# A change to a kernel

A Trainium2 kernel in raw Bass. Each change is traced through the code before it is run; then its result is given, and at the end why.

## The inputs

From the reference program:

~~~python
kernel_name = 'mk_audio_tower_d1_tok_audfeat256_r4_f00f58'
~~~

The reference program's inputs, by name, type and shape:

~~~text
x: float32 [8, 4, 750]
L0_tok_W1: float32 [64, 4]
L0_tok_b1: float32 [64]
L0_tok_W2: float32 [64, 64]
L0_tok_b2: float32 [64]
L0_tok_W3: float32 [64, 4]
L0_tok_b3: float32 [64]
L0_tok_W4: float32 [64, 64]
L0_tok_b4: float32 [64]
L0_attn_wqv_w: float32 [1536, 64]
L0_attn_wqv_b: float32 [1536]
L0_attn_wk: float32 [8, 64]
L0_attn_fanin_w: float32 [64, 64]
L0_attn_fanin_b: float32 [64]
L0_ffn_Wg: float32 [8, 64]
L0_ffn_bg: float32 [8]
L0_ffn_W1: float32 [8, 256, 64]
L0_ffn_b1: float32 [8, 256]
L0_ffn_W2: float32 [8, 64, 256]
L0_ffn_b2: float32 [8, 64]
~~~

## The kernel

This version passes the check below. Parts that the changes do not touch are left out, as marked.

~~~python
import concourse.bass as bass
from concourse import mybir
from contextlib import ExitStack
F32 = mybir.dt.float32
BF16 = mybir.dt.bfloat16
ALU = mybir.AluOpType
ACT = mybir.ActivationFunctionType
AX = mybir.AxisListType
B, DIMS, L, D = 8, 4, 750, 64
TOK = B * L
ROUNDS = 8
HALF = L // 2
CH = 125
NC = TOK // CH
NH = 8
HP = NH // 2
NE, HID = 8, 256
EPS = 1e-5
HALF_NH = NH // 2
QUADS = 8
QUARTER = HALF - HALF // 2
NT = -(-QUARTER // QUADS)
LQUADS = QUARTER - QUADS * (NT - 1)
PART = D // 2
COLS = 2 * QUARTER
GROUP = 6
NG = NT // GROUP
# ... lines 28 to 36 left out
EC = 500
# ... lines 38 to 40 left out
NLOADS = 1 + 4 + 16 + 8 * HALF_NH + 4 * HALF_NH
NPARTS = 1 + 2 * HALF_NH
NQS, NVS = HALF_NH, 3
VCH = 120
# ... lines 45 to 53 left out
def quads(t):
    return LQUADS if t == NT - 1 else QUADS
# ... lines 56 to 67 left out
STEPS = first_step(NT)
TURN = -(-STEPS // RING) * RING
class Attention:
    def __init__(self, ctx, sbuf, semaphore):
        self.qx = [sbuf(ctx, f"qx{k}", [128, 2, HALF_NH, L]) for k in range(2)]
        self.xs = [sbuf(ctx, f"xs{k}", [128, 2, 2, QUARTER]) for k in range(2)]
        self.ksum = sbuf(ctx, "ksum", [128, L], BF16)
        self.vb = [sbuf(ctx, f"vb{k}", [128, NT, D]) for k in range(2)]
        self.vf = [sbuf(ctx, f"vf{k}", [128, NBLK, D]) for k in range(2)]
        self.ex = [sbuf(ctx, f"ex{k}", [128, 32 * NBLK]) for k in range(2)]
        self.exts = sbuf(ctx, "exts", [128, 2, NBLK, 4, GROUP, QUADS])
        self.ext = [self.exts[:, k, :, :, :, :] for k in range(2)]
        self.pair_in = [semaphore(ctx, f"pair_in{k}") for k in range(2)]
        self.xs_stored = semaphore(ctx, "xs_stored")
        self.h_stored = semaphore(ctx, "h_stored")
        self.ks_stored = semaphore(ctx, "ks_stored")
        self.q_stored = [semaphore(ctx, f"q_stored{k}") for k in range(NQS)]
        self.v_stored = [semaphore(ctx, f"v_stored{k}") for k in range(NVS)]
    def flat_ext(self, k, lo, hi):
        return self.exts[lo:hi, k, :, :, :, :].rearrange("p k h t r -> p (k h t r)")
# ... lines 88 to 94 stand in the diff
                    p0 = 32 * (2 * h + a)
                    queue.dma_start(self.xs[g][p0:p0 + 32, 0, :, 0:QUARTER - a],
                                    scratch_x[64 * h:64 * h + 64, bass.ds(b, 1), QUARTER * a:QUARTER * a + QUARTER - a]
                                    .rearrange("(k w) o c -> w k (o c)", k=2)).then_inc(into, 16)
            for part_w in range(2):
                for dup in range(4):
                    for k in range(2):
                        row = 64 * k + PART * part_w
                        queue.dma_start(self.qx[g][32 * dup:32 * dup + 32, part_w, k:HALF_NH:2, :],
                                        scratch_qk[bass.ds(n * 2, 2), row:row + PART, :]
                                        .rearrange("o p c -> p o c")).then_inc(into, 16)
        elif part <= HALF_NH:
            j = part - 1
            head = HALF_NH * g + j
            cols = slice(NH * D + head * D, NH * D + head * D + D)
            for h in range(2):
                for a in range(2):
                    row = b * HALF + h * TC + QUARTER * a
                    p0 = 32 * j + QUADS * (2 * h + a)
                    queue.dma_start(self.vb[g][p0:p0 + QUADS, 0:NT - 1, :],
                                    scratch_v[bass.ds(row, QUADS * (NT - 1)), cols]
                                    .rearrange("(t p) d -> p t d", p=QUADS)).then_inc(into, 16)
                    queue.dma_start(self.vb[g][p0:p0 + LQUADS - a, NT - 1, :],
                                    scratch_v[bass.ds(row + QUADS * (NT - 1), LQUADS - a), cols]).then_inc(into, 16)
        else:
            j = part - 1 - HALF_NH
            head = HALF_NH * g + j
            cols = slice(head * D, head * D + D)
            for h in range(2):
                row = b * HALF + h * TC
                queue.dma_start(self.vf[g][32 * j:32 * j + 32, h * HBLK:(h + 1) * HBLK - 1, :],
                                scratch_v[bass.ds(row, 32 * (HBLK - 1)), cols]
                                .rearrange("(t p) d -> p t d", p=32)).then_inc(into, 16)
                queue.dma_start(self.vf[g][32 * j:32 * j + LBLK, (h + 1) * HBLK - 1, :],
                                scratch_v[bass.ds(row + 32 * (HBLK - 1), LBLK), cols]).then_inc(into, 16)
def build(nc, A, out):
    scratch_qk = nc.dram_tensor("scratch_qk", (B * HP, 128, L), F32, kind="Internal").ap()
    scratch_h = nc.dram_tensor("scratch_h", (128, TC), F32, kind="Internal").ap()
    scratch_ks = nc.dram_tensor("scratch_ks", (2 * NH * 3, TOK), BF16, kind="Internal").ap()
    scratch_x = nc.dram_tensor("scratch_x", (128, B, HALF), F32, kind="Internal").ap()
    scratch_v = nc.dram_tensor("scratch_v", (TOK, 2 * NH * D), F32, kind="Internal").ap()
    whole = ExitStack()
    with whole:
        def sbuf(ctx, name, shape, dt=F32):
            return ctx.enter_context(nc.sbuf_tensor(name, shape, dt))
        def psum(ctx, name, shape):
            return ctx.enter_context(nc.psum_tensor(name, shape, F32))
        def semaphore(ctx, name):
            return ctx.enter_context(nc.semaphore(name))
# ... lines 144 to 150 stand in the diff
            phase_attend(nc, sbuf, psum, semaphore, at, oacc, window, ratio, select, scratch_x, scratch_qk, scratch_ks, scratch_v)
        phase_feed(nc, A, out, sbuf, psum, semaphore, scratch_h, oacc)
def phase_tokens(nc, A, sbuf, psum, semaphore, at, oacc, window, ratio, select, scratch_h, scratch_x, scratch_qk, scratch_ks, scratch_v):
    with ExitStack() as ctx:
        w1b = sbuf(ctx, "w1b", [128, 2, 128])
# ... lines 156 to 162 stand in the diff
        w32 = sbuf(ctx, "w32", [128, 3 * NH * D])
        bq = sbuf(ctx, "bq", [128, HP])
        bqw = sbuf(ctx, "bqw", [128, HP])
        bv = sbuf(ctx, "bv", [128, 2 * NH * D])
        wkc = sbuf(ctx, "wkc", [128, HP])
        wkd = sbuf(ctx, "wkd", [128, 2 * NH])
        wka = sbuf(ctx, "wka", [128, 2 * NH])
        wks = sbuf(ctx, "wks", [128, HP])
        wkr = sbuf(ctx, "wkr", [128, HP])
        wqr = sbuf(ctx, "wqr", [128, HP, 2, D])
        signs = sbuf(ctx, "signs", [128, HP, 2, 2 * NH])
        weights = semaphore(ctx, "weights")
        signs_made = semaphore(ctx, "signs_made")
        with ExitStack() as inner:
# ... lines 177 to 180 left out
            ps = [psum(inner, f"ps{k}", [128, 2, 512]) for k in range(4)]
# ... lines 182 to 193 left out
            with nc.Block() as block:
                @block.sync
                def _(sp):
                    sp.dma_start(x10[:, :, :], A["x10"].rearrange("k (b l) -> k b l", b=B // 2)).then_inc(loaded, 16)
                    sp.dma_start(w1b[:, :, :], A["w1b"].rearrange("k (s m) -> k s m", s=2)).then_inc(loaded, 16)
                    sp.dma_start(w2d[:, :], A["w2d"]).then_inc(loaded, 16)
                    sp.dma_start(w4d[:, :], A["w4d"]).then_inc(loaded, 16)
                    sp.dma_start(w3b[:, :], A["w3b"]).then_inc(loaded, 16)
                    sp.dma_start(x7[:, :], A["x7"]).then_inc(loaded, 16)
                    sp.dma_start(w32[:, :], A["wqv"]).then_inc(weights, 16)
# ... lines 204 to 210 stand in the diff
                    sp.dma_start(ident[:, :], A["ident"]).then_inc(weights, 16)
                    sp.wait_ge(weights, 16 * NWB)
                @block.gpsimd
                def _(pool):
                    pool.memset(state[:, :, 0:1], 0.0).then_inc(zeroed, 1)
                    pool.memset(last[:, :, 1:2], 0.0).then_inc(zeroed, 1)
                    pool.memset(last[:, :, L:L + 1], 0.0).then_inc(zeroed, 1)
                    pool.memset(signs[:, :, :, :], 0.0).then_inc(cleared, 1)
                    pool.memset(window[:, :, :, :], 0.0).then_inc(cleared, 1)
                @block.tensor
                def _(pe):
                    pe.wait_ge(loaded, 16 * NLOAD)
                    pe.wait_ge(zeroed, 3)
                    def into(b, h, lo=0, hi=128):
                        return ps[b % 4][lo:hi, h, 0:HALF]
                    def from_input(t, p):
# ... lines 227 to 229 left out
                        for b in (2 * p, 2 * p + 1):
                            for h in range(2):
                                lo = 32 * (2 * (b % 2) + h)
                                mm = pe.matmul(into(b, h), w1b[lo:lo + 10, (t + 1) % 2 * (b % 2), :],
                                               x10[lo:lo + 10, p, :], start=True, stop=(t == 0))
                            if t == 0:
                                mm.then_inc(summed, 1)
                    def from_state(t, p):
                        pe.wait_ge(kept_act, t * 4 - 3 + p)
                        pe.wait_ge(kept_vec, t * 4 - 3 + p)
                        for turn in range(2):
                            for b in (2 * p, 2 * p + 1):
                                for lo in (0, 64):
                                    h = turn ^ (lo // 64)
                                    to = lo if b % 2 == 0 else 64 - lo
                                    mm = pe.matmul(into(b, h, to, to + 64), w2d[lo:lo + 64, :],
                                                   state[lo:lo + 64, b, h * HALF:(h + 1) * HALF],
                                                   start=False, stop=True)
                                if turn == 1:
                                    mm.then_inc(summed, 1)
# ... lines 250 to 265 left out
                    for b in range(B):
                        for h in range(2):
                            mm = pe.matmul(ps[b // 2][64 * h:64 * h + 64, b % 2, 0:HALF], w3b[:, :],
                                           x7[:, b * L + h * HALF:b * L + (h + 1) * HALF], start=False, stop=True)
                        mm.then_inc(mixed, 1)
                def two(buf, lo, p0=0, p1=128):
                    return lambda b: buf[p0:p1, b, lo:lo + L].rearrange("p (h c) -> p h c", h=2)
# ... lines 273 to 291 left out
                def _(vec):
# ... lines 293 to 303 left out
                        for b in range(1, B, 2):
                            vec.wait_ge(summed, t * B + b + 1)
                            vec.tensor_scalar(two(state, 1)(b), ps[b % 4][:, :, 0:HALF], 0.0, None,
                                              ALU.max).then_inc(kept_vec, 1)
                    for b in range(1, B, 2):
                        vec.wait_ge(summed, (ROUNDS - 1) * B + b + 1)
                        vec.tensor_scalar(two(last, 2, 0, 64)(b), ps[b % 4][0:64, :, 0:HALF], 0.0, None, ALU.max)
                        vec.tensor_scalar(reversed_half(last, b), ps[b % 4][64:128, :, 0:HALF], 0.0, None,
# ... lines 312 to 318 stand in the diff
                    link(vec.tensor_tensor(wka[:, :], wka[:, :], wkd[:, :], ALU.max))
                    vec.tensor_tensor(wkr[:, :], wkc[:, :], wks[:, :], ALU.mult)
                    link(vec.tensor_scalar(wka[:, :], wka[:, :], TINY, None, ALU.max))
                    for a in range(2):
                        diag = signs[:, :, a, :]
                        for p in range(HP):
                            for k in range(4):
                                head, lo = 2 * p + k // 2, PART * k
                                at_k = 2 * HALF_NH * (head // HALF_NH) + HALF_NH * (k % 2) + head % HALF_NH
                                vec.tensor_copy(diag[lo:lo + PART, p, at_k:at_k + 1], wks[lo:lo + PART, p:p + 1])
# ... lines 329 to 332 left out
                    vec.tensor_tensor(ratio[:, :], ratio[:, :], wka[:, 0:NH], ALU.mult)
                    link(vec.tensor_scalar(wkr[:, :], wkr[:, :], TINY, None, ALU.max))
                    link(vec.reciprocal(wkr[:, :], wkr[:, :]))
                    link(vec.tensor_tensor(wkr[:, :], wkr[:, :], wks[:, :], ALU.mult))
                    vec.tensor_tensor(bqw[:, :], bq[:, :], wkr[:, :], ALU.mult).then_inc(signs_made, 1)
# ... lines 338 to 341 left out
        with ExitStack() as inner:
# ... lines 343 to 359 left out
            pq = psum(inner, "pq", [128, 2, 512])
            pv = [psum(inner, f"pv{k}", [128, 2, 512]) for k in range(2)]
            px = psum(inner, "px", [128, 512])
            py = psum(inner, "py", [128, 512])
# ... lines 364 to 377 left out
            part = semaphore(inner, "part")
# ... lines 379 to 388 left out
            def queries_of(k):
                c = (k * VCH + VCH - 1) // EC
                lo, hi = c * EC // HALF * HP, (c + 1) * EC // HALF * HP
                mine = [i for i in range(NVC) if (i * VCH + VCH - 1) // EC == c]
                at_k = k - mine[0]
                return range(lo + at_k * (hi - lo) // len(mine), lo + (at_k + 1) * (hi - lo) // len(mine))
            def bank(c):
# ... lines 396 to 398 left out
            rows_ks = scratch_ks.rearrange("(h k) (b a t) -> k a h b t", k=3, b=B, a=2)
            with nc.Block() as block:
# ... lines 401 to 420 left out
                def _(pe):
                    def mean(c):
                        if c:
                            pe.wait_ge(x_made, c)
                        pe.matmul(px[:, 0:EC], avg[:, :], ht[:, cols(c)], start=True, stop=True).then_inc(mean_sum, 1)
                    def var(c):
                        pe.wait_ge(sq_made, c + 1)
                        for k in range(SUB):
                            cc = c * SUB + k
                            mm = pe.matmul(py[0:CH, 2 * k:2 * k + 2], sq[:, cc * CH:(cc + 1) * CH], hsum[:, :], start=True, stop=True)
                        mm.then_inc(var_sum, 1)
                    def spread(c):
                        pe.wait_ge(rstd_made, c + 1)
                        for k in range(SUB):
                            for h in range(2):
                                mm = pe.matmul(px[64 * h:64 * h + 64, k * CH:(k + 1) * CH],
                                               rstd[:, SUB * c + k, h:h + 1].to_broadcast([CH, D]),
                                               ident[0:CH, 0:CH], start=True, stop=True)
                        mm.then_inc(spread_made, 1)
                    def sums(c):
# ... lines 441 to 445 left out
                        pe.matmul(bank(c)[0:4 * NH, 0:EC], wqs[:, :, :].rearrange("p a h -> p (a h)"), xt[:, cols(c)],
# ... lines 447 to 452 left out
                    def q(n):
# ... lines 454 to 457 left out
                        for h in range(2):
                            mm = pe.matmul(pq[:, h, 0:HALF], w32[64 * h:64 * h + 64, p * 128:(p + 1) * 128],
                                           xt[64 * h:64 * h + 64, b * HALF:(b + 1) * HALF], start=True, stop=True)
                        mm.then_inc(q_sum, 1)
                    def v(k):
                        pe.wait_ge(x_made, -(-(k + 1) * VCH // EC))
                        for f in range(2):
                            if k:
                                pe.wait_ge(v_made, 2 * k - 1 + f)
                            for h in range(2):
                                mm = pe.matmul(pv[f][0:VCH, h, :], xt[64 * h:64 * h + 64, k * VCH:(k + 1) * VCH],
                                               w32[64 * h:64 * h + 64, (1 + f) * 512:(2 + f) * 512], start=True, stop=True)
                            mm.then_inc(v_sum, 1)
# ... lines 471 to 476 left out
                    for p in range(HP):
                        mm = pe.matmul(pq[0:4 * NH, 1, 0:1], signs[:, p, :, :].rearrange("p a h -> p (a h)"), bq[:, p:p + 1],
                                       start=(p == 0), stop=(p == HP - 1))
                    mm.then_inc(signed, 1)
# ... lines 481 to 490 left out
                def _(pool):
                    pool.memset(eps[:, :], EPS).then_inc(eps_set, 1)
                    pool.tensor_copy(hsum[:, 0:1], avg[:, 0:1]).then_inc(eps_set, 1)
                    pool.tensor_copy(hsum[:, 1:2], avg[:, 127:128]).then_inc(eps_set, 1)
                    pool.memset(wqs[:, :, :], 0.0).then_inc(zero_set, 1)
                    pool.memset(at.ksum[:, :], 0.0)
                    pool.memset(at.xs[0][:, :, :, :], 0.0)
                    pool.memset(at.vb[0][:, NT - 1, :], 0.0)
# ... lines 499 to 520 left out
                def _(act):
# ... lines 522 to 528 left out
                    def sums(c):
                        act.wait_ge(ks_sum, c + 1)
                        act.activation(ks32[:, cols(c)], bank(c)[0:4 * NH, 0:EC], ACT.Identity, bias=bqs[:, :]).then_inc(ks_kept, 1)
# ... lines 532 to 550 left out
                    def first_pair(part):
# ... lines 552 to 559 left out
                        at.load_part(part, act, 0, 0, 0, scratch_x, scratch_qk, scratch_ks, scratch_v)
# ... lines 561 to 578 left out
                def _(vec):
# ... lines 580 to 585 left out
                    def normal(c):
                        vec.wait_ge(spread_made, c + 1)
                        vec.tensor_tensor(xt[:, cols(c)], cen[:, cols(c)], px[:, 0:EC], ALU.mult).then_inc(x_made, 1)
# ... lines 589 to 606 left out
def phase_attend(nc, sbuf, psum, semaphore, at, oacc, window, ratio, select, scratch_x, scratch_qk, scratch_ks, scratch_v):
    with ExitStack() as ctx:
        ring = sbuf(ctx, "ring", [128, RING, HALF_NH, L])
        qx, xs, ksum, vb, vf, ex, ext = at.qx, at.xs, at.ksum, at.vb, at.vf, at.ex, at.ext
        pair_in = at.pair_in
        zsum = sbuf(ctx, "zsum", [128, 2])
        rz = sbuf(ctx, "rz", [128, 2])
        kx = sbuf(ctx, "kx", [128, 2, NT])
# ... lines 615 to 621 stand in the diff
        kx_made = semaphore(ctx, "kx_made")
        made_vec = semaphore(ctx, "made_vec")
# ... lines 624 to 630 stand in the diff
        a_made = semaphore(ctx, "a_made")
        ext_made = semaphore(ctx, "ext_made")
        group_done = semaphore(ctx, "group_done")
        o_kept = semaphore(ctx, "o_kept")
        NPAIR = 2 * B
# ... lines 636 to 642 stand in the diff
            return len(steps(t))
        def merges_before(t):
            return sum(merged(u) for u in range(t))
        def due(place, i, t):
            return i == min(place, rows(t) - 1)
        def flat(buf):
            return buf.rearrange("p j c -> p (j c)")
        with nc.Block() as block:
# ... lines 651 to 657 stand in the diff
                    sp.wait_ge(at.q_stored[k], 16 * len(range(k, B * HP, NQS)))
                for k in range(NVS):
                    sp.wait_ge(at.v_stored[k], 16 * len(range(k, NVC, NVS)))
                sp.wait_ge(at.h_stored, 16)
                def load(n, b, g):
                    sp.wait_ge(group_done, n * NG + 1)
                    sp.sem_inc(turn_c, 1)
                    for part in range(NPARTS):
                        at.load_part(part, sp, n, b, g, scratch_x, scratch_qk, scratch_ks, scratch_v)
# ... lines 667 to 671 left out
                sp.sem_inc(pair_in[0], 16 * NLOADS)
            @block.tensor
            def _(pe):
                def back(T, g, t, b):
                    pe.wait_ge(a_made, T + 3)
                    if t == 0:
                        pe.wait_ge(o_kept, b * 2 + (g + 1))
                    for u in range(4):
                        h, w0 = u // 2, 32 * (u % 2)
                        pe.matmul(acc[g][32 * u:32 * u + 32, 0:COLS], vb[g][:, t, w0:w0 + 32],
                                  ex[t % 2][:, h * HPAD:h * HPAD + COLS],
                                  start=(t == 0), stop=False, skip_group_check=True)
                def forward(T, g, q, part, parts):
                    if part == 0:
                        pe.wait_ge(ext_made, T + 2)
                    lo = q * GROUP * QUADS
                    cols = min(GROUP * QUADS, QUARTER - lo)
                    buf = ext[(NG * g + q) % 2]
                    for k in range(part * NBLK // parts, (part + 1) * NBLK // parts):
                        for u in range(4):
                            h, w0 = u // 2, 32 * (u % 2)
                            mm = pe.matmul(acc[g][32 * u:32 * u + 32, 0:COLS].rearrange("p (a c) -> p a c", a=2)[:, :, lo:lo + cols],
                                           vf[g][:, k, w0:w0 + 32],
                                           buf[:, k, 2 * h:2 * h + 2, :, :].rearrange("p a t r -> p a (t r)")[:, :, 0:cols],
                                           start=False, stop=(q == NG - 1 and k == NBLK - 1), skip_group_check=True)
                    if part == parts - 1:
# ... lines 698 to 710 stand in the diff
                    mm.then_inc(sums_made, 1)
# ... lines 712 to 720 stand in the diff
                        if scalar_step(quad, part):
                            pe.wait_ge(made_act, n * NA + made_before(t, i + 1, True))
                        else:
                            pe.wait_ge(made_vec, n * NV + made_before(t, i + 1, False))
                        slot = (first_step(t) + i) % RING
                        for h in range(2):
                            for j in range(HALF_NH):
                                mm = pe.matmul(bank[32 * j:32 * j + 32, h, 0:HALF],
                                               window[:, min(part, 1), HALF_NH * g + j, QUADS - 1 - quad:QUADS + 31 - quad],
                                               ring[:, slot, j, h * HALF:(h + 1) * HALF],
                                               start=False, stop=(i == rows(t) - 1), skip_group_check=True)
                        mm.then_inc(ring_free, 1 if t < NT - 1 or i < rows(t) - 1 else 1 + TURN - STEPS)
                        if i == BACK_AT:
                            if t >= 2:
                                back(T - 2, g, t - 2, b)
                            else:
                                back(T - 2, 1 - g, NT - 2 + t, b)
                        if i == FORWARD_AT and t % GROUP:
                            if t >= GROUP:
                                forward(n * NT + (t // GROUP * GROUP - 1), g, t // GROUP - 1, t % GROUP - 1, GROUP - 1)
                            else:
                                forward(n * NT - 1, 1 - g, NG - 1, t % GROUP - 1, GROUP - 1)
                pe.matmul(acc[1][:, 0:HALF], zero[:, 0:128], zero[:, 0:HALF], start=True, stop=False, skip_group_check=True)
                pe.matmul(acc[1][:, HALF:COLS], zero[:, 0:128], zero[:, 0:COLS - HALF], start=True, stop=False, skip_group_check=True)
                for h in range(2):
                    mm = pe.matmul(sc[1][:, h, 0:HALF], zero[:, 0:128], zero[:, 0:HALF], start=True, stop=True)
                mm.then_inc(ring_free, RING)
                sums(0, 0)
                with pe.Fori(0, B) as b:
                    for g in range(2):
                        for t in range(NT):
                            tile(b * 2 + g, g, t, b)
                back(NPAIR * NT - 2, 1, NT - 2, B)
                back(NPAIR * NT - 1, 1, NT - 1, B)
                forward(NPAIR * NT - 1, 1, NG - 1, 0, 1)
            @block.scalar
            def _(act):
                def finish(g, t, done):
                    par = t % 2
                    act.wait_ge(ring_free, done)
                    act.activation(ex[par][:, :].rearrange("p (h c) -> p h c", h=2)[:, :, 0:HALF], sc[par][:, :, 0:HALF],
                                   ACT.Exp, scale=-2.0 / D ** 0.5, bias=kx[:, g, t:t + 1],
                                   accum_out=zsum[:, par:par + 1]).then_inc(ex_made, 1)
                def pair(b, g):
# ... lines 765 to 768 left out
                    for t in range(NT):
                        for i, (quad, part) in enumerate(steps(t)):
                            k = first_step(t) + i
                            c = QUADS * t + quad
                            if scalar_step(quad, part):
                                act.wait_ge(ring_free, n * TURN + (k + 1))
                                act.activation(flat(ring[:, k % RING, :, :]), flat(qx[g][:, part, :, :]), ACT.Abs,
                                               bias=xs[g][:, 1, part, c:c + 1], scale=0.5).then_inc(made_act, 1)
                            if due(EXP_AT, i, t):
                                if t == 0:
                                    act.wait_ge(kx_made, n + 2)
                                if t:
# ... lines 781 to 786 stand in the diff
                act.wait_ge(ring_free, NPAIR * TURN + RING)
                finish(1, NT - 1, NPAIR * TURN + RING)
            @block.vector
# ... lines 790 to 800 stand in the diff
                    for j in range(HALF_NH):
                        vec.tensor_scalar(ring[:, slot, j, :], qx[g][:, 0, j, :], xs[g][:, 0, 0, c:c + 1],
                                          ratio[:, HALF_NH * g + j:HALF_NH * g + j + 1], ALU.max, ALU.mult).then_inc(low_made, 1)
                    vec.wait_ge(low_made, n * (HALF_NH * NM) + HALF_NH * (merges_before(t) + 1))
                    vec.scalar_tensor_tensor(flat(ring[:, slot, :, :]), flat(qx[g][:, 1, :, :]), xs[g][:, 0, 1, c:c + 1],
                                             flat(ring[:, slot, :, :]), ALU.max, ALU.add).then_inc(made_vec, 1)
                def add_one(T, par):
                    vec.wait_ge(ex_made, T + 3)
                    vec.tensor_scalar(rz[:, par:par + 1], zsum[:, par:par + 1], 1.0, None, ALU.add).then_inc(z_made, 1)
                def invert(T, par):
                    vec.wait_ge(z_made, T + 2)
                    vec.reciprocal(rz[:, par:par + 1], rz[:, par:par + 1]).then_inc(rz_made, 1)
                def scale(T, par):
                    vec.wait_ge(rz_made, T + 2)
                    vec.tensor_scalar(ex[par][:, :], ex[par][:, :], rz[:, par:par + 1], None,
                                      ALU.mult).then_inc(a_made, 1)
                def turn(T, n, g, t):
                    vec.wait_ge(a_made, T + 3)
# ... lines 819 to 821 left out
                    if t == NT - 1 and g == 1:
# ... lines 823 to 834 left out
                def pair(b, g):
# ... lines 836 to 838 left out
                    for t in range(NT):
                        T = n * NT + (t - 1)
                        par = (t + 1) % 2
                        for i, (quad, part) in enumerate(steps(t)):
                            k = first_step(t) + i
                            c = QUADS * t + quad
                            if not scalar_step(quad, part):
                                vec.wait_ge(ring_free, n * TURN + (k + 1))
                            if part == 2:
                                both(n, g, t)
                            elif not scalar_step(quad, part):
                                vec.tensor_scalar(flat(ring[:, k % RING, :, :]), flat(qx[g][:, part, :, :]),
                                                  xs[g][:, 0, part, c:c + 1], xs[g][:, 1, part, c:c + 1],
# ... lines 852 to 864 stand in the diff
                                scale(T, par)
                            if due(EXT_AT, i, t):
                                if t:
                                    turn(T, n, g, t - 1)
                                else:
                                    turn(T, n, 1 - g, NT - 1)
                            if t == GROUP and due(KEEP_AT, i, t):
# ... lines 872 to 878 stand in the diff
                T = NPAIR * NT - 1
                add_one(T, 1)
                invert(T, 1)
                scale(T, 1)
                turn(T, NPAIR, 1, NT - 1)
                keep(NPAIR, 1, B)
def phase_feed(nc, A, out, sbuf, psum, semaphore, scratch_h, oacc):
    with ExitStack() as ctx:
# ... lines 887 to 894 left out
        w2t = sbuf(ctx, "w2t", [128, NE, 2, D])
# ... lines 896 to 898 left out
        ident = sbuf(ctx, "ident_d", [128, 128])
        fant = sbuf(ctx, "fant", [128, 128])
        fbc = sbuf(ctx, "fbc", [128, 1])
        avg = sbuf(ctx, "avg_d", [128, 128])
# ... lines 903 to 916 left out
        part = [sbuf(ctx, f"part{k}", [128, EC]) for k in range(2)]
        acc = [sbuf(ctx, f"sum{k}", [128, EC]) for k in range(2)]
        res = [sbuf(ctx, f"res{k}", [CH, SUB, 2, D]) for k in range(2)]
        pu = [psum(ctx, f"pu{k}", [128, 2, 512]) for k in range(2)]
        pd = psum(ctx, "pd", [128, 512])
        pc = psum(ctx, "pc", [128, 512])
        px = psum(ctx, "px_d", [128, 512])
        py = psum(ctx, "py_d", [128, 512])
# ... lines 925 to 969 left out
        with nc.Block() as block:
            @block.sync
            def _(sp):
                sp.dma_start(fant[:, :], A["fant"]).then_inc(w_first, 16)
                sp.dma_start(avg[:, :], A["avg"]).then_inc(w_first, 16)
                sp.dma_start(fbc[:, :], A["fbc"]).then_inc(w_first, 16)
                sp.dma_start(hx[:, :], scratch_h).then_inc(h_in, 16)
                sp.dma_start(ident[:, :], A["ident"]).then_inc(w_gate, 16)
                sp.dma_start(wgt[:, :], A["wgt"]).then_inc(w_gate, 16)
                sp.dma_start(bg[:, :], A["bg"].partition_broadcast(CH)).then_inc(w_gate, 16)
                sp.dma_start(first_of[:, :], A["first"].partition_broadcast(CH)).then_inc(w_gate, 16)
                sp.dma_start(w1t[:, :], A["w1t"]).then_inc(w_up, 16)
                sp.dma_start(b1c[:, :], A["b1c"]).then_inc(w_up, 16)
                sp.dma_start(pick32[:, :, :].rearrange("p e m -> p (e m)"), A["pick"]).then_inc(w_down, 16)
                sp.dma_start(w2t[:, :, :, :].rearrange("p e h d -> p (e h d)"), A["w2t"]).then_inc(w_down, 16)
                sp.dma_start(b2c[:, :], A["b2c"]).then_inc(w_down, 16)
# ... lines 986 to 993 left out
            def _(pool):
# ... lines 995 to 997 left out
                pool.tensor_copy(hsum[:, 0:1], avg[:, 0:1]).then_inc(eps_set, 1)
                pool.tensor_copy(hsum[:, 1:2], avg[:, 127:128]).then_inc(eps_set, 1)
# ... lines 1000 to 1002 left out
            def _(pe):
# ... lines 1004 to 1008 left out
                def mean(c):
                    pe.wait_ge(h_made, c + 1)
                    pe.matmul(px[:, 0:EC], avg[:, :], h2[:, cols(c)], start=True, stop=True).then_inc(mean_sum, 1)
                def var(c):
# ... lines 1013 to 1015 left out
                    for k in range(SUB):
                        mm = pe.matmul(py[0:CH, 2 * k:2 * k + 2], sq[:, k * CH:(k + 1) * CH], hsum[:, :], start=True, stop=True)
                    mm.then_inc(var_sum, 1)
                def spread(c):
                    pe.wait_ge(rstd_made, c + 1)
                    for k in range(SUB):
                        for h in range(2):
                            mm = pe.matmul(px[64 * h:64 * h + 64, k * CH:(k + 1) * CH],
                                           rstd[:, k, h:h + 1].to_broadcast([CH, D]), ident[0:CH, 0:CH], start=True, stop=True)
                    mm.then_inc(spread_made, 1)
                def gates(c):
                    pe.wait_ge(x_made, c + 1)
                    for k in range(SUB):
                        mm = pe.matmul(py[0:CH, 2 * NE * k:2 * NE * (k + 1)], xt[:, c * EC + k * CH:c * EC + (k + 1) * CH],
                                       wgt[:, :], start=True, stop=True)
                    mm.then_inc(gate_sum, 1)
                def turn_shares(c):
                    pe.wait_ge(combined, c + 1)
                    for k in range(SUB):
                        mm = pe.transpose(py[0:2 * NE, k * CH:(k + 1) * CH],
                                          comb[:, k, :, :].rearrange("p a e -> p (a e)"), ident[0:CH, 0:CH])
                    mm.then_inc(c_turned, 1)
                def turns(c):
# ... lines 1039 to 1041 left out
                    for s in range(SUB):
                        mm = pe.transpose(py[0:CH, s * 128:(s + 1) * 128], acc[c % 2][:, s * CH:(s + 1) * CH], ident[:, :])
                    mm.then_inc(y_turned, 1)
                def ups(n):
                    c, e = n // NE, n % NE
                    pe.wait_ge(x_made, c + 1)
                    for u in range(2):
# ... lines 1049 to 1051 left out
                        for h in range(2):
                            mm = pe.matmul(pu[u][:, h, 0:EC], w1t[64 * h:64 * h + 64, m:m + 128],
                                           xt[64 * h:64 * h + 64, cols(c)], start=True, stop=True)
                        mm.then_inc(up, 1)
# ... lines 1056 to 1061 left out
                def downs(n):
# ... lines 1063 to 1066 left out
                    for u in range(2):
                        for h in range(2):
                            mm = pe.matmul(pd[64 * h:64 * h + 64, 0:EC], w2t[:, e, u, :], hid[n % 2][:, u, h, :],
                                           start=(u == 0), stop=(u == 1))
                    mm.then_inc(down, 1)
# ... lines 1072 to 1177 left out
            def _(vec):
# ... lines 1179 to 1184 left out
                def gated(c):
                    vec.wait_ge(sg_made, c + 1)
                    vec.tensor_tensor(sg[:, cols(c)], flat[:, cols(c)], sg[:, cols(c)], ALU.mult).then_inc(g_made, 1)
# ... lines 1188 to 1197 left out
                def normal(c):
                    vec.wait_ge(spread_made, c + 1)
                    vec.tensor_tensor(xt[:, cols(c)], cen[:, :], px[:, 0:EC], ALU.mult).then_inc(x_made, 1)
                def rows(buf):
                    return buf[:, :, :, :].rearrange("p c a e -> p (c a) e")
                def each(buf):
                    return buf[:, :].unsqueeze(2).to_broadcast([CH, 2 * SUB, NE])
                def first_largest(scores, top, onehot, scratch):
                    link(vec.reduce_max(top[:, :], rows(scores), axis=AX.X))
                    link(vec.tensor_tensor(rows(scratch), rows(scores), each(top), ALU.is_equal))
                    link(vec.tensor_tensor(rows(scratch), rows(scratch),
                                           first_of[:, :].unsqueeze(1).to_broadcast([CH, 2 * SUB, NE]), ALU.mult))
                    link(vec.reduce_max(gpick[:, :], rows(scratch), axis=AX.X))
                    link(vec.tensor_tensor(rows(onehot), rows(scratch), each(gpick), ALU.is_equal))
                def choose(c):
                    vec.wait_ge(gate_sum, c + 1)
                    link(vec.tensor_tensor(rows(gs), py[0:CH, 0:2 * SUB * NE].rearrange("p (c e) -> p c e", e=NE),
                                           bg[:, :].unsqueeze(1).to_broadcast([CH, 2 * SUB, NE]), ALU.add))
                    first_largest(gs, gtop, ga, gc)
                    vec.tensor_tensor(rows(gex), rows(gs), each(gtop), ALU.subtract).then_inc(shifted, 1)
                    link(vec.scalar_tensor_tensor(rows(gs), rows(ga), LOW, rows(gs), ALU.mult, ALU.add))
                    first_largest(gs, gnext, gb, gc)
                    link(vec.tensor_tensor(rows(ga), rows(ga), rows(gb), ALU.add))
                    vec.wait_ge(gexp, c + 1)
                    link(vec.tensor_tensor(rows(gex), rows(gex), rows(ga), ALU.mult))
                    link(vec.reduce_sum(gnext[:, :], rows(gex), axis=AX.X))
                    link(vec.reciprocal(gnext[:, :], gnext[:, :]))
                    vec.tensor_tensor(rows(comb), rows(gex), each(gnext), ALU.mult).then_inc(combined, 1)
# ... lines 1226 to 1232 left out
                def add(n):
# ... lines 1234 to 1238 left out
                    vec.scalar_tensor_tensor(part[n % 2][:, :], pd[:, 0:EC], b2c[:, e:e + 1], cb[n % 2][:, :],
                                             ALU.add, ALU.mult).then_inc(c_used, 1)
# ... lines 1241 to 1281 left out
def arrange(inputs):
    import numpy as np
    g = {k: np.asarray(v) for k, v in inputs.items()}
    f = np.float32
    xf = g["x"].transpose(1, 0, 2).reshape(DIMS, TOK)
    xr = g["x"][:, :, ::-1].transpose(1, 0, 2).reshape(DIMS, TOK)
    ones = np.ones((3, TOK), f)
    z4 = np.zeros((DIMS, D), f)
    w1, w2, w3, w4 = (g[f"L0_tok_W{k}"].T for k in (1, 2, 3, 4))
    b1, b2, b3, b4 = (g[f"L0_tok_b{k}"][None, :] for k in (1, 2, 3, 4))
    straight = np.concatenate([np.concatenate([w1, z4], 1), np.concatenate([z4, w1], 1),
                               np.concatenate([b1, b1], 1), np.concatenate([b2, b2], 1)])
    both = np.concatenate([xf, xr, ones[0:2]])
    x10, w1b = np.zeros((128, B // 2, HALF), f), np.zeros((128, 2, 128), f)
    for k in range(4):
        w1b[32 * k:32 * k + 10, 0] = straight
        w1b[32 * k:32 * k + 10, 1] = np.roll(straight, D, axis=1)
# ... lines 1299 to 1310 stand in the diff
        half = slice(D * h, D * h + D)
        avg[half, half] = 1.0 / D
        fant[half, half] = g["L0_attn_fanin_w"].T
        wgt[half, NE * h:NE * h + NE] = g["L0_ffn_Wg"].T
        for e in range(NE):
            for k in range(3):
                pick[32 * k + NE * h + e, e, half] = 1.0
    wq = w[0:NH * D].reshape(HP, 128, D).transpose(1, 0, 2)
    W1, W2 = g["L0_ffn_W1"], g["L0_ffn_W2"]
    return {
# ... lines 1321 to 1327 stand in the diff
        "fant": fant, "fbc": np.concatenate([g["L0_attn_fanin_b"]] * 2)[:, None],
        "wgt": wgt, "bg": g["L0_ffn_bg"],
        "first": np.arange(NE, 0, -1).astype(f), "pick": pick.reshape(128, NE * 128),
        "w1t": np.concatenate([W1.transpose(2, 0, 1).reshape(D, NE * HID)] * 2),
        "b1c": g["L0_ffn_b1"].reshape(2 * NE, 128).T,
        "w2t": W2.reshape(NE, D, 2, 128).transpose(3, 0, 2, 1).reshape(128, NE * 2 * D),
        "b2c": np.concatenate([g["L0_ffn_b2"].T] * 2),
    }
def kernel(**inputs):
    import numpy as np
# ... lines 1338 to 1341 left out
    for name, a in arrange(inputs).items():
        a = np.ascontiguousarray(a)
        arrays[f"in_{name}"] = a
        aps[name] = nc.dram_tensor(f"in_{name}", a.shape, F32, kind="ExternalInput").ap()
    out = nc.dram_tensor("out_h", (B, L, D), F32, kind="ExternalOutput").ap()
# ... lines 1347 to 1349 left out
~~~

## The check

Each version is built for the chip and then run in the instruction-level simulator with its race detector on. The run must end, and the outputs must be finite and agree with the reference within bounds. A version can fail by a data race, a semaphore race, a deadlock, NaN or inf, wrong values, a read of memory that it has not written, or a refusal by the build. The simulator fills memory that was never written with NaN and refuses most reads of bytes that still belong to an earlier tile.

## Change 1, to the kernel above

~~~diff
--- before.py
+++ after.py
@@ -88,7 +88,7 @@
     def load_part(self, part, queue, n, b, g, scratch_x, scratch_qk, scratch_ks, scratch_v):
         into = self.pair_in[g]
         if part == 0:
-            queue.dma_start(self.ksum[0:6 * HALF_NH, :], scratch_ks[6 * HALF_NH * g:6 * HALF_NH * (g + 1),
+            queue.dma_start(self.ksum[6 * HALF_NH * g:6 * HALF_NH * (g + 1), :], scratch_ks[6 * HALF_NH * g:6 * HALF_NH * (g + 1),
                                                                     bass.ds(b * L, L)]).then_inc(into, 16)
             for h in range(2):
                 for a in range(2):
@@ -144,7 +144,7 @@
         oacc = sbuf(whole, "oacc", [128, 1 + B, HALF])
         window = sbuf(whole, "window", [128, 2, NH, WIN])
         ratio = sbuf(whole, "ratio", [128, NH])
-        select = sbuf(whole, "select", [128, 128], BF16)
+        select = sbuf(whole, "select", [128, 2, 128], BF16)
         with ExitStack() as middle:
             at = Attention(middle, sbuf, semaphore)
             phase_tokens(nc, A, sbuf, psum, semaphore, at, oacc, window, ratio, select, scratch_h, scratch_x, scratch_qk, scratch_ks, scratch_v)
@@ -156,7 +156,7 @@
         w2d = sbuf(ctx, "w2d", [128, D])
         w4d = sbuf(ctx, "w4d", [128, D])
         w3b = sbuf(ctx, "w3b", [7, D])
-        select32 = sbuf(ctx, "select32", [128, 128])
+        select32 = sbuf(ctx, "select32", [128, 2, 128])
         ht = sbuf(ctx, "ht", [128, TC])
         avg = sbuf(ctx, "avg", [128, 128])
         ident = sbuf(ctx, "ident", [128, 128])
@@ -204,7 +204,7 @@
                     sp.dma_start(wkc[:, :], A["wkc"]).then_inc(weights, 16)
                     sp.dma_start(wkd[:, :], A["wkd"]).then_inc(weights, 16)
                     sp.dma_start(bq[:, :], A["bq"]).then_inc(weights, 16)
-                    sp.dma_start(select32[:, :], A["select"]).then_inc(weights, 16)
+                    sp.dma_start(select32[:, :, :], A["select"].rearrange("p (g m) -> p g m", g=2)).then_inc(weights, 16)
                     sp.dma_start(bv[:, :], A["bv"].partition_broadcast(128)).then_inc(weights, 16)
                     sp.dma_start(wqr[:, :, :, :], A["wqr"].rearrange("p (c a d) -> p c a d", c=HP, a=2)).then_inc(weights, 16)
                     sp.dma_start(avg[:, :], A["avg"]).then_inc(weights, 16)
@@ -312,7 +312,7 @@
                                           ALU.max).then_inc(kept_vec, 1)
                     vec.wait_ge(weights, 16 * NWB)
                     vec.wait_ge(cleared, 2)
-                    vec.tensor_copy(select[:, :], select32[:, :])
+                    vec.tensor_copy(select[:, :, :], select32[:, :, :])
                     vec.tensor_scalar(wks[:, :], wkc[:, :], 0.0, -2.0, ALU.is_lt, ALU.mult)
                     link(vec.tensor_scalar(wka[:, :], wkd[:, :], -1.0, None, ALU.mult))
                     vec.tensor_scalar(wks[:, :], wks[:, :], 1.0, None, ALU.add)
@@ -615,7 +615,7 @@
         zero = oacc[0:8, 0, :]
         sc = [psum(ctx, f"sc{k}", [128, 2, 512]) for k in range(2)]
         acc = [psum(ctx, f"acc{k}", [128, 512]) for k in range(2)]
-        kept = psum(ctx, "kept", [128, 2, 512])
+        kept = psum(ctx, "kept", [128, 512])
         turn_c = semaphore(ctx, "turn_c")
         halves_made = semaphore(ctx, "halves_made")
         low_made = semaphore(ctx, "low_made")
@@ -624,7 +624,6 @@
         made_act = semaphore(ctx, "made_act")
         ring_free = semaphore(ctx, "ring_free")
         sums_made = semaphore(ctx, "sums_made")
-        bank_set = semaphore(ctx, "bank_set")
         ex_made = semaphore(ctx, "ex_made")
         z_made = semaphore(ctx, "z_made")
         rz_made = semaphore(ctx, "rz_made")
@@ -636,7 +635,6 @@
         NA = made_before(NT - 1, STEPS, True)
         NV = STEPS - NA
         NM = sum(merged(t) for t in range(NT))
-        KX = 400
         EXP_AT, FILL_AT, Z_AT, RZ_AT, A_AT, EXT_AT, KEEP_AT = 6, 8, 8, 8, 10, 12, 14
         BACK_AT, FORWARD_AT = 2, 5
         def rows(t):
@@ -651,7 +649,6 @@
             @block.sync
             def _(sp):
                 sp.sem_inc(group_done, NG)
-                sp.sem_inc(ex_made, 1)
                 sp.sem_inc(a_made, 1)
                 sp.sem_inc(o_kept, 1)
                 for k in range(NQS):
@@ -698,13 +695,9 @@
                         mm.then_inc(group_done, 1)
                 def sums(g, b):
                     pe.wait_ge(pair_in[g], b * (16 * NLOADS) + 16 * NLOADS)
-                    for h in range(2):
-                        for j in range(HALF_NH):
-                            mm = pe.matmul(kept[32 * j:32 * j + 32, h, 0:HALF], select[:, 32 * j:32 * j + 32],
-                                           ksum[:, h * HALF:(h + 1) * HALF], start=True, stop=True)
                     for j in range(HALF_NH):
                         for part in range(2):
-                            mm = pe.matmul(kept[32 * j:32 * j + 32, 0, KX:KX + NT],
+                            mm = pe.matmul(kept[32 * j:32 * j + 32, 0:NT],
                                            window[:, part, HALF_NH * g + j, QUADS - 1:QUADS + 31],
                                            xs[g][:, 0, part, 0:QUARTER:QUADS], start=(part == 0), stop=(part == 1),
                                            skip_group_check=True)
@@ -712,9 +705,12 @@
                 def tile(n, g, t, b):
                     T = n * NT + t
                     bank = sc[t % 2]
-                    pe.wait_ge(bank_set, T + 1)
+                    pe.wait_ge(ex_made, T + 1)
+                    for h in range(2):
+                        for j in range(HALF_NH):
+                            pe.matmul(bank[32 * j:32 * j + 32, h, 0:HALF], select[:, g, 32 * j:32 * j + 32],
+                                      ksum[:, h * HALF:(h + 1) * HALF], start=True, stop=False, skip_group_check=True)
                     if t == NT - 1:
-                        pe.wait_ge(bank_set, (n + 1) * NT)
                         pe.wait_ge(kx_made, n + 2)
                         sums(1 - g, b + g)
                     for i, (quad, part) in enumerate(steps(t)):
@@ -781,6 +777,7 @@
                                     finish(g, t - 1, n * TURN + (first_step(t) + RING))
                                 else:
                                     finish(1 - g, NT - 1, n * TURN + RING)
+                act.sem_inc(ex_made, 1)
                 with act.Fori(0, B) as b:
                     pair(b, 0)
                     pair(b, 1)
@@ -790,11 +787,7 @@
             def _(vec):
                 def key_sums(pairs, g):
                     vec.wait_ge(sums_made, pairs)
-                    vec.tensor_scalar(kx[:, g, :], kept[:, 0, KX:KX + NT], 1.0 / D ** 0.5, None, ALU.mult).then_inc(kx_made, 1)
-                def fill(pairs, t):
-                    par = t % 2
-                    vec.wait_ge(sums_made, pairs)
-                    vec.tensor_copy(sc[par][:, :, 0:HALF], kept[:, :, 0:HALF]).then_inc(bank_set, 1)
+                    vec.tensor_scalar(kx[:, g, :], kept[:, 0:NT], 1.0 / D ** 0.5, None, ALU.mult).then_inc(kx_made, 1)
                 def both(n, g, t):
                     slot = first_step(t) % RING
                     c = QUADS * t
@@ -852,13 +845,9 @@
                                                   ALU.max, ALU.add).then_inc(made_vec, 1)
                             if due(Z_AT, i, t):
                                 add_one(T, par)
-                            if due(FILL_AT, i, t):
+                            if due(FILL_AT, i, t) and t == NT - 1:
                                 vec.wait_ge(ex_made, n * NT + (t + 2))
-                                if t == NT - 1:
-                                    key_sums(n + 2, 1 - g)
-                                    fill(n + 2, 0)
-                                else:
-                                    fill(n + 1, t + 1)
+                                key_sums(n + 2, 1 - g)
                             if due(RZ_AT, i, t):
                                 invert(T, par)
                             if due(A_AT, i, t):
@@ -872,7 +861,6 @@
                                 keep(n, 1 - g, b + g)
                 vec.memset(kx[:, 1, :], 0.0).then_inc(kx_made, 1)
                 key_sums(1, 0)
-                fill(1, 0)
                 with vec.Fori(0, B) as b:
                     pair(b, 0)
                     pair(b, 1)
@@ -1299,12 +1287,13 @@
         for p in range(B // 2):
             x10[32 * k:32 * k + 10, p] = both[:, p * 2 * L + k * HALF:p * 2 * L + (k + 1) * HALF]
     w, bias, wk = g["L0_attn_wqv_w"], g["L0_attn_wqv_b"], g["L0_attn_wk"]
-    select = np.zeros((128, 128), f)
+    select = np.zeros((128, 2, 128), f)
     for p in range(128):
         for part in range(2):
             if not on_scalar(p % QUADS, part):
-                lo = 3 * (HALF_NH * part + p // 32)
-                select[lo:lo + 3, p] = -0.5
+                for pair in range(2):
+                    lo = 6 * HALF_NH * pair + 3 * (HALF_NH * part + p // 32)
+                    select[lo:lo + 3, pair, p] = -0.5
     avg, fant, pick = np.zeros((128, 128), f), np.zeros((128, 128), f), np.zeros((128, NE, 128), f)
     wgt = np.zeros((128, 2 * NE), f)
     for h in range(2):
@@ -1321,7 +1310,7 @@
         "x10": x10.reshape(128, B // 2 * HALF), "x7": np.concatenate([xf, ones]),
         "w1b": w1b.reshape(128, 256), "w2d": np.concatenate([w2, w2]),
         "w4d": np.concatenate([w4, w4]), "w3b": np.concatenate([w3, b3, b4, b4]),
-        "ident": np.eye(128, dtype=f), "select": select, "avg": avg,
+        "ident": np.eye(128, dtype=f), "select": select.reshape(128, 256), "avg": avg,
         "wqr": np.stack([wq, wq], 2).reshape(128, HP * 2 * D),
         "wqv": np.concatenate([w.T, w.T]), "bq": bias[0:NH * D].reshape(HP, 128).T, "bv": bias[NH * D:],
         "wkc": wk.reshape(HP, 128).T, "wkd": np.tile(wk.reshape(NH, 2, PART).transpose(2, 1, 0).reshape(PART, 2 * NH), (4, 1)),
~~~

### Trace

1. Hunks in the diff's order.
 - `load_part`: the `ksum` destination moves from rows `0:6 * HALF_NH` to `6 * HALF_NH * g:6 * HALF_NH * (g + 1)`.
 - `select` (bf16) and `select32` (fp32): shape [128,128] becomes [128,2,128]; the DMA and the `tensor_copy` follow.
 - `kept`: [128,2,512] becomes [128,512], two PSUM banks to one.
 - `bank_set` and `KX` are removed.
 - sync: `sp.sem_inc(ex_made, 1)` is removed; scalar gains `act.sem_inc(ex_made, 1)` before its loop.
 - `sums`: the select matmuls go; the key sums land in `kept[..., 0:NT]`.
 - `tile`: waits `ex_made` at T + 1, then eight matmuls `select[:, g, ...]` by `ksum` with `start=True` into `sc[t % 2]`.
 - vector: `fill` is removed; inside `pair`, `key_sums` stays for t == NT - 1 only.
 - `arrange`: `select` gets a pair axis and is reshaped to (128, 256).

2. Constants. L = 750, HALF = 375, QUARTER = 375 - 187 = 188, NT = ceil(188/8) = 24, GROUP = 6, NG = 4, HALF_NH = 4. So g = 0 uses `ksum` rows 0:24 and g = 1 uses rows 24:48. A DMA starting at partition 24 is a plain partition slice, and source and destination are both bf16 [24, 750]. Shapes agree.

3. Does `select` match? For pair g, `lo = 24 * g + 3 * (4 * part + p // 32)` runs from 24g to 24g + 21, with three rows each. Largest row: 24 + 21 + 2 = 47, inside the 48. The columns of `select[:, g, :]` are zero outside rows 24g:24g + 24. The host array is (128, 256), and `rearrange("p (g m) -> p g m", g=2)` splits it g-major, as `reshape` packed it. The arithmetic is right as long as the other rows are finite.

4. Are the other rows ever unwritten? `pool.memset(at.ksum[:, :], 0.0)` clears all 128 partitions in the token phase. In pair 0, rows 24:48 hold zero or loaded sums. Zero weights times finite data give zero, so NaN is not the concern.

5. PSUM banks. `sc` takes 2 x 2 banks, `acc` 2, `kept` now 1: seven of eight. Each select matmul writes a 32-partition quadrant and one bank per h. The Trainium skill states that `first_mm` clears bits over the bank and the written quadrants; the four j values are four quadrants and the two h values two banks, so no start clears another's partial sum. The later ring matmuls with `start=False` add to the same 375 columns. Before, vector data sat under bits set by PE; now PE seeds the bank itself. Sound.

6. The `ex_made` count. act gives 1. In tile 0, `finish(1 - g, NT - 1, ...)` is the dummy for tile -1 and brings it to 2. The finish of tile u brings it to u + 3. Tile T waits for T + 1, which is the finish of tile T - 2, the last reader of the bank with the same parity. T = 0 needs 1: the `sem_inc`. T = 1 needs 2: the dummy finish, reading `sc[1]`. T = 23 needs 24: the finish of tile 21. The old chain had `fill` wait for `n * NT + (t + 2)` before tile t + 1, the same threshold, so no new cycle arises. Vector's `add_one` wait T + 3 is unchanged in value. One engine now makes every increment of `ex_made`, so no mixture of increments meets a wait early.

7. `key_sums` and `kept`. PE `sums` at tile NT - 1 waits `kx_made` at n + 2 before writing `kept`. Vector makes 1 by the memset, 1 by `key_sums(1, 0)`, then one per pair; n = 0 needs 2, met before pair 0's end. Vector then waits `sums_made` at n + 2 before reading. The removed `bank_set` wait also guarded `kept`, but only against `fill`, which is gone. This closes.

8. Now the life of `ksum`. Previously the only PE reads were inside `sums`, behind `pair_in[g]`, once before the loop and then once per pair at tile 23. Now every tile reads `ksum[:, h * HALF:(h + 1) * HALF]`, all 128 partitions, whatever g. Question: can the load of the other pair's rows overlap those reads? The loader has `sp.wait_ge(group_done, n * NG + 1)` and then `load_part`. Its n indexes `scratch_qk` by `bass.ds(n * 2, 2)`, so n is the pair being loaded.

9. Counting `group_done`. SP seeds 4. In pair 0, `forward` runs at t % 6 = 1..5; for t < 6 it is the dummy group of the pair before, and its last part, at t = 5, increments to 5. Tiles 11, 17 and 23 bring it to 6, 7, 8. The load of pair 1 (g = 1) waits for 1 * 4 + 1 = 5, so it is released by pair 0's tile 5. It then writes `ksum[24:48, :]` on a DMA.

10. Meanwhile PE goes on with pair 0, g = 0. Tile 6 waits `ex_made` at 7, then reads `ksum[0:128, 0:375]` and `ksum[0:128, 375:750]`, rows 24:48 included. The zero weights do not stop the read. The next PE wait on `pair_in[1]` is in `sums(1, ...)` at tile 23, and that comes after tile 23's own select matmuls. So tiles 6 to 23 of pair 0 read rows 24:48 with no ordering against the DMA that writes them. Could the left-out lines 667 to 671 hold the load back? They call it and hold no load back, and the load must end before `sums` at tile 23 can pass its `pair_in[1]` wait; tile 23's select matmuls are issued directly before that with no signal that SP could wait on between them.

11. A middle trip. Load of pair 2 (g = 0) waits for 9, reached at pair 1's tile 5 (8 + 1). It rewrites rows 0:24 while pair 1's tiles 6 to 23 read all 128 rows through `select[:, 1, ...]`. The same conflict recurs up to the last loaded pair. Within its own rows the scheme is safe: pair 0's reads of rows 0:24 end before pair 1's tile 5.

12. Weighing. Layout, weights, banks and semaphore counts hold. Values would likely be right too, since the racing rows meet zero weights and finite data. The fault is the unordered DMA write to the other pair's `ksum` rows under full-height matmul reads. It arises on every schedule because no wait separates them, and the check runs a race detector. Forecast: a data race on `ksum`, first between pair 1's load and tiles of pair 0.

Verdict before the run: it fails with a data race (chance of passing: 5 in 100).

### Result

The version failed with a data race.

~~~text
RaceCondition: Single-core race (core 0)
READ(ksum) without proper synchronization with prior op WRITE(ksum) that updates pair_in1 to 16, but this READ only waited on pair_in1 >= 0. The prior op is SDMA packets on HWDGE queue of SP (qSPDynamicHW) engines 0,1,2,3,4,5,6,7,8,9,10,11 (#44 on engine 0).
Prior Instruction I-1776 :  SP DMACopy out=[dt.bfloat16@ksum_set+18000:[[750, 24], [1, 750]], R64[SP_bcreg0_lo:SP_bcreg0_hi]] in=[dt.bfloat16@scratch_ks_set:R[SP_tmp_1774][[6000, 24], [1, 750]], R64[SP_bcreg0_lo:SP_bcreg0_hi]] queue=qSPDynamicHW mode=Copy oob_is_err=True cce_op=AluOpType.bypass single_packet=False ant_dge_precooked=True  update:S[pair_in1]+=16
Current Instruction I-3736 :  PE Matmult wait:S[ex_made]>=R[PE_tmp_3733] out=[dt.float32@sc0_set:[[1024, 32], [1, 375]]] in=[dt.bfloat16@ksum_set:[[750, 128], [1, 375]], dt.bfloat16@select_set:[[256, 128], [1, 32]]] start_tensor_calc=True stop_tensor_calc=False tile_size=(128, 32) tile_position=(0, 0) 
~~~

## Trying a fix

Steps 8 to 10 already found this fault. I-1776 is pair 1's `ksum` load, `[750, 24]` at offset 18000, raising `pair_in1`; I-3736 is the PE Matmult in `tile`, reading `ksum` as `[750, 128]` behind `ex_made` alone. A repair must limit that read to pair g's rows, each pair starting on a 32-row boundary.

~~~diff
--- before.py
+++ after.py
@@ -89,5 +89,5 @@
         into = self.pair_in[g]
         if part == 0:
-            queue.dma_start(self.ksum[6 * HALF_NH * g:6 * HALF_NH * (g + 1), :], scratch_ks[6 * HALF_NH * g:6 * HALF_NH * (g + 1),
+            queue.dma_start(self.ksum[32 * g:32 * g + 6 * HALF_NH, :], scratch_ks[6 * HALF_NH * g:6 * HALF_NH * (g + 1),
                                                                     bass.ds(b * L, L)]).then_inc(into, 16)
             for h in range(2):
@@ -709,6 +709,8 @@
                     for h in range(2):
                         for j in range(HALF_NH):
-                            pe.matmul(bank[32 * j:32 * j + 32, h, 0:HALF], select[:, g, 32 * j:32 * j + 32],
-                                      ksum[:, h * HALF:(h + 1) * HALF], start=True, stop=False, skip_group_check=True)
+                            pe.matmul(bank[32 * j:32 * j + 32, h, 0:HALF],
+                                      select[32 * g:32 * g + 6 * HALF_NH, g, 32 * j:32 * j + 32],
+                                      ksum[32 * g:32 * g + 6 * HALF_NH, h * HALF:(h + 1) * HALF],
+                                      start=True, stop=False, skip_group_check=True)
                     if t == NT - 1:
                         pe.wait_ge(kx_made, n + 2)
@@ -1293,5 +1295,5 @@
             if not on_scalar(p % QUADS, part):
                 for pair in range(2):
-                    lo = 6 * HALF_NH * pair + 3 * (HALF_NH * part + p // 32)
+                    lo = 32 * pair + 3 * (HALF_NH * part + p // 32)
                     select[lo:lo + 3, pair, p] = -0.5
     avg, fant, pick = np.zeros((128, 128), f), np.zeros((128, 128), f), np.zeros((128, NE, 128), f)
~~~

Pair g now reads rows 32g to 32g + 23 only, after `sums(g, ...)` waited for their load; the next load of those rows waits on `group_done` from the following pair's tile 5. Host weights, DMA and both operands share the offset, and no space is added. The risk is the build's or simulator's handling of 24-row tiles seeding banks that 128-row matmuls then extend, though ten-row tiles at multiples of 32 already pass in the token phase. Chance of passing: 86 in 100.

The patched version passed the check.

The run confirms that the build accepts the 24-row tiles and that values stay within bounds; it was not run on a chip. The patch cures the overlap and gives up neither the per-tile seeding nor the early load. "A repair must limit that read to pair g's rows" is too strong as a rule on ordering: a separate `ksum` buffer for each g would also part read from write, and would need no 32-row start for the second one, though this kernel has no SBUF left for it. The three hunks were tested together, none alone.

## Why change 1 failed

The rule behind the message: a PE read and a DMA write of the same bytes need an ordering, by a wait on one side or the other, whatever weights the bytes meet. Before the change the full-height read stood in `sums`, behind `pe.wait_ge(pair_in[g], ...)`, and the next load waited for the following pair's tile 5.

On a chip, not run, harm is unlikely: the code gives the raced rows zero weights and both old and new values are finite, so the checker alone likely objects.

The trace in hindsight. The forecast was right. Step 10 decided it, with the count of step 9. Step 10 raised the left-out lines around the calls of `load`, and the message settles that doubt: the write and the read have no ordering between them. The message does not print the tile, so tile 6 stays likely. The failing run did not reach the recurrence of step 11; the patched version passed, so its separate rows hold for the later pairs too.

To carry over. When a read of a shared buffer is moved or repeated, compare the full range it reads with the bytes that the next load may already be writing; zero weights mask finite values but leave the access unordered.
